# A change to a kernel

A Trainium2 kernel in raw Bass. Each change is traced through the code before it is run; then its result is given, and at the end why.

## The inputs

From the reference program:

~~~python
kernel_name = 'mk_gnn_resnorm_d2_gnn_r8_f34a00'
~~~

The reference program's inputs, by name, type and shape:

~~~text
x: float32 [3125, 1024]
src: int32 [50000]
dst: int32 [50000]
L0_gnn_W: float32 [1024, 1024]
L0_gnn_att_src: float32 [4, 256]
L0_gnn_att_dst: float32 [4, 256]
L0_gnn_bias: float32 [1024]
L1_gnn_rms_w: float32 [1024]
L1_gnn_W_down: float32 [1024, 256]
L1_gnn_Wl: float32 [256, 256]
L1_gnn_Wr: float32 [256, 256]
L1_gnn_att: float32 [4, 64]
L1_gnn_W_up: float32 [256, 1024]
~~~

## The kernel

This version passes the check below. Parts that the changes do not touch are left out, as marked.

~~~python
import concourse.bass as bass
from concourse import mybir
from contextlib import ExitStack
F32 = mybir.dt.float32
I32 = mybir.dt.int32
BF16 = mybir.dt.bfloat16
ALU = mybir.AluOpType
ACT = mybir.ActivationFunctionType
AX = mybir.AxisListType
P = 128
N, E, D, H, C = 3125, 50000, 1024, 4, 256
HID = 256
HD = HID // H
KD = D // P
KH = HID // P
NT = -(-N // P)
# ... lines 17 to 20 left out
NC = -(-E // P)
# ... lines 22 to 24 left out
U = 4
LOWT = BF16
WN = 64
NW = -(-N // WN)
NWP = 2 * NT
T = -(-(NC + NW - 1) // (2 * U)) * 2 * U
MISS = 4096.0
TB = T // NB
NG = T // U
NGC = -(-NC // U)
RINGC = 64
GU = 5
NU = NG // GU
LAG = 3
# ... lines 39 to 44 stand in the diff
BIG = 1e30
SLOPE = 0.2
# ... lines 47 to 52 left out
XLW = HID + H
XRW = HID + 2 * H
HS = HD + 2
def wait(eng, sem, value):
    if not isinstance(value, int) or value > 0:
        eng.wait_ge(sem, value)
class Chain:
    def __init__(self, eng, sem, per=0, base=0):
        self.eng, self.sem, self.per, self.base, self.k = eng, sem, per, base, 0
# ... lines 62 to 68 left out
def pipelined(eng, n, stages, ahead=4, ring=2, unroll=1, stops=()):
    last = n + max(lag for lag, _ in stages)
    first = ahead + -ahead % ring
    body = ring * unroll
    count = max(0, (n - first) // body)
    def turns(v0, v1):
        for v in range(v0, min(v1, last)):
            for lag, f in stages:
                t = v - lag
                if 0 <= t < n:
                    f(t, t % ring, t // ring)
    turns(0, first)
    at, end = first, first + count * body
    for stop, act in [*stops, (end, None)]:
        assert at <= stop <= end and (stop - first) % body == 0
        if stop > at:
            with eng.Fori(0, (stop - at) // body) as i:
                for par in range(body):
                    for lag, f in stages:
                        c = at + par - lag
                        f(body * i + c, c % ring, unroll * i + c // ring)
        at = stop
        if act:
            act()
    turns(end, last)
def bc(ap, shape):
    return ap.to_broadcast(shape)
class StepTiles:
    def __init__(self, eng, dtab, name, steps=U, tiles=NT):
        self.eng, self.dtab, self.steps, self.tiles = eng, dtab, steps, tiles
        self.regs = [eng.alloc_register(f"{name}_d{j}") for j in range(steps)]
    def load(self, g):
        self.eng.reg_load(self.regs, self.dtab[0:1, bass.ds(g * self.steps, self.steps)])
        return [self.eng.snap(r, min_val=0, max_val=self.tiles - 1) for r in self.regs]
class PoolGather:
    def __init__(self, pool, rows, bound):
        self.pool, self.bound, self.rows = pool, bound, rows
        pool.reg_mov(bound, rows - 1)
    def wait(self, sem, value):
        if isinstance(value, int) and value <= 0:
            return
        self.pool.wait_ge(sem, value)
        self.pool.reg_alu(self.bound, self.bound, self.rows - 1, ALU.min)
    def rows_of(self, out, table, idx):
        return self.pool.indirect_dma_start(out, None, table, bass.IndirectOffsetOnAxis(ap=idx, axis=0),
                                            bounds_check=self.bound, oob_is_err=False)
ROW = E // 125
EC = -(-E // P)
# ... lines 117 to 119 left out
def order_edges(nc, sem, psum, dst, src, dst_t, src_t, bound, load_weights, arena,
                constants):
    assert KEY_BLOCKS * KEYS == E and ROW * 125 == E
    with ExitStack() as ph:
        def sb(name, shape, dt=F32):
            return ph.enter_context(nc.sbuf_tensor("order_" + name, shape, dt))
# ... lines 126 to 136 left out
        edge = sb("edge", [P, EC])
# ... lines 138 to 245 left out
def gnn_kernel(nc, x, src, dst, w0, att_s, att_d, bias, rms_w, w_down, wl, wr, att1, w_up, out):
    dst_t = nc.dram_tensor("dst_ordered", (E,), I32, kind="Internal").ap()
    src_t = nc.dram_tensor("src_ordered", (E,), I32, kind="Internal").ap()
    edge_t = nc.dram_tensor("edge_table", (T, 4 * P), F32, kind="Internal").ap()
    local_t = nc.dram_tensor("local_dst", (T, P), BF16, kind="Internal").ap()
    low_t = nc.dram_tensor("src_low", (T, P), BF16, kind="Internal").ap()
# ... lines 252 to 258 stand in the diff
        return top.enter_context(nc.semaphore(name))
    setup_sems = []
# ... lines 261 to 266 stand in the diff
        ident = keep("ident", [P, P])
        iotar = keep("iotar", [P, P])
        pidx = keep("pidx", [P, 1])
        ldst = keep("ldst", [P, T])
        wdst = keep("wdst", [P, T])
        isrc = keep("isrc", [P, T], I32)
# ... lines 273 to 275 left out
        dtab, wtab, ctab, tick = tabs[0:1, :], tabs[32:33, :], tabs[64:65, :], tabs[96:97, :]
# ... lines 277 to 285 left out
        front = top.enter_context(ExitStack())
        w_sb = front.enter_context(nc.sbuf_tensor("w0_sb", [P, KD, D], F32))
        ga = front.enter_context(nc.sbuf_tensor("ga", [P, NGC * U, H], F32))
        nt0 = front.enter_context(nc.sbuf_tensor("nt0", [P, NT, PARTS, 2 * H], BF16))
        as0 = front.enter_context(nc.sbuf_tensor("as0", [P, NT, PARTS, H], BF16))
        chi = front.enter_context(nc.sbuf_tensor("chi", [P, NPICK, U], F32))
        xT_all = acc[:].rearrange("p t (k n) -> p t k n", k=KD)
        bound = nc.gpsimd.alloc_register("row_bound")
        psum = top.enter_context(nc.psum_tensor("banks", [P, 8, 512], F32))
# ... lines 295 to 300 stand in the diff
            gather = PoolGather(pool, N, bound)
            for p in turns:
                if p >= 2:
# ... lines 304 to 313 stand in the diff
                return ph.enter_context(nc.sbuf_tensor(name, shape, dt))
            w9f = w9[:].rearrange("p t n -> p (t n)")
            atts, attd = w9f[:, 0:D], w9f[:, D:2 * D]
            NJ = 4
            junk = w9f[:, 2 * D:2 * D + NJ * C].rearrange("p (j n) -> p j n", j=NJ)
            NPAIR = -(-NT // 2)
            GROUPS, COLS = 4, 32
            QUADS = [range(q, min(q + GROUPS, NPAIR)) for q in range(0, NPAIR, GROUPS)]
# ... lines 322 to 382 left out
            s_lt = setup_sem("s_ltst")
# ... lines 384 to 391 left out
            s_at = setup_sem("s_at")
            s_all = setup_sem("s_all")
            s_as = setup_sem("s_as")
            s_low = setup_sem("s_low")
            s_lowst = setup_sem("s_lowst")
            def load_weights(sp):
                sp.dma_start(atts, att_s.rearrange("h c -> (h c)").partition_broadcast(P)).then_inc(s_att, 16)
                sp.dma_start(attd, att_d.rearrange("h c -> (h c)").partition_broadcast(P)).then_inc(s_att, 16)
                for k in range(KD):
                    sp.dma_start(w_sb[:, k, :], w0[k * P:(k + 1) * P, :]).then_inc(s_w[k >= W_FIRST], 16)
# ... lines 402 to 723 left out
        rows = w_sb[:].rearrange("p (g j) n -> p g j n", g=2)
        with ExitStack() as ph:
            def sb(name, shape, dt=F32):
                return ph.enter_context(nc.sbuf_tensor(name, shape, dt))
            xp_st = sb("xp_st", [P, 2, D])
            bias_bc = sb("bias_bc", [P, D])
            lt = sb("lt_bc", [P, GU, U, P], BF16)
            onehot_t = sb("onehot_t", [P, 2, U, P], BF16)
# ... lines 732 to 739 left out
            KEPT = 12
# ... lines 741 to 760 stand in the diff
            s_ws = sem("scan_ws")
            nc.clear_and_free_semaphores(setup_sems)
            def pairs(eng, unit):
                for u in range(2):
                    unit(u, u, u)
                with eng.Fori(1, PICK_UNITS // 2) as pair:
# ... lines 767 to 770 left out
            with nc.Block() as block:
# ... lines 772 to 775 left out
                def _(sp):
                    sp.dma_start(bias_bc[:], bias.partition_broadcast(P)).then_inc(s_bias, 16)
# ... lines 778 to 832 left out
                def _(pe):
                    tiles = StepTiles(pe, dtab, "p1")
# ... lines 835 to 928 left out
                def _(dve):
# ... lines 930 to 933 left out
                    def onehots(g, i, s, m):
                        dve.wait_ge(s_lt[i], 16 * m + 16)
                        wait(dve, s_pg, g - 1)
                        nc.vector.tensor_scalar(onehot_t[:, s].rearrange("p j e -> p (j e)"),
                                                lt[:, i].rearrange("p j e -> p (j e)"), pidx[:], None,
                                                ALU.is_equal).then_inc(s_ot, 1)
# ... lines 940 to 1089 left out
                    last.then_inc(s_xe, 1)
                    scan.end(link.k)
        with ExitStack() as ph:
            def sb(name, shape, dt=F32):
                return ph.enter_context(nc.sbuf_tensor(name, shape, dt))
            rows_c = sb("rows0_c", [P, 1, U, D])
            slots = [rows[:, 0], rows[:, 1], rows_c[:, 0]]
            onehot = sb("onehot0", [P, 2, U, WN])
            wone = sb("wone", [P, 2, U, H, WN])
            accw = acc[:].rearrange("p t (w n) -> p (t w) n", w=2)
            s_o = sem("p2_o")
# ... lines 1101 to 1106 stand in the diff
                    nc.gpsimd.memset(acc[:, NU:NT, :], 0.0).then_inc(s_zero, 1)
                    gather = PoolGather(pool, N, bound)
                    for i in range(2):
                        gather.wait(s_xs[i], 16 * ((NT - 1) // 2))
                    gather.wait(s_last_xp, 32)
                    for i in range(T):
                        g, j = i // U, i % U
                        if i == 2 * U:
                            gather.wait(s_clr, 1)
                        gather.wait(s_mm, i - 3 * U + 1)
                        gather.rows_of(slots[g % 3][:, j, :], xp_t, isrc[:, i:i + 1]).then_inc(s_r[g % 3][j], 16)
                @block.scalar
                def _(act):
                    def weights(g, s, m):
                        s = s % 2
                        act.wait_ge(s_o, g + 1)
                        for j in range(U):
                            wait(act, s_mm, (g - 2) * U + j + 1)
                            for h in range(H):
                                last = nc.scalar.activation(wone[:, s, j, h, :], onehot[:, s, j, :], ACT.Copy,
                                                            scale=w9[:, bass.ds(g * U + j, 1), h:h + 1].rearrange("p a b -> p (a b)"))
# ... lines 1128 to 1149 left out
                def _(dve):
                    tiles = StepTiles(dve, wtab, "p2", U, NW)
# ... lines 1152 to 1184 left out
        with ExitStack() as ph:
            def sb(name, shape, dt=F32):
                return ph.enter_context(nc.sbuf_tensor(name, shape, dt))
            zn = sb("zn", [P, NT, W9])
            wd = sb("wd", [P, KD, HID])
            rmsw = sb("rmsw", [P, KD])
            wlr = sb("wlr", [P, KH, 2 * XLW])
            att_bc = sb("att_bc", [P, HID])
# ... lines 1193 to 1196 left out
            eps = sb("eps", [P, 2])
            xpt = sb("xpt", [P, 3, D])
            xin = sb("xin5", [P, 3, D])
            g0 = w9[:].rearrange("p t n -> p (t n)")[:, 0:3 * D].rearrange("p (s n) -> p s n", s=3)
            y = sb("y", [P, 3, D])
            xT = sb("xT5", [P, 2, KD, P])
            st = sb("st5", [P, 2, 12])
            mv = sb("mv", [P, 2, 2])
            mark = sb("mark5", [P, 1])
            sd = sb("sd", [P, 2])
            rs = sb("rs", [P, 2, 2])
            ss = sb("ss", [P, 2])
            sr = sb("sr", [P, 2])
            rr = sb("rr", [P, 2])
            hd = sb("hd", [P, 2, HID])
            hT = sb("hT", [P, 2, KH, P])
            xls = sb("xls", [P, 2, XLW])
            tmp2 = sb("tmp52", [P, HID])
            relu_part = sb("relu_part", [P, H])
# ... lines 1216 to 1235 stand in the diff
                    def store_x1(t, s, m):
                        s2, m2, s3, m3 = slots(s, m)
                        order.wait(S["x1"], t + 1)
                        pool.dma_start(x1_t[bass.ds(t * P, P), :], y[:, s3, :]).then_inc(s_x1s[s3], 16)
                    def store_xl(t, s, m):
                        s2, m2, s3, m3 = slots(s, m)
                        order.wait(S["sf"], t + 1)
                        pool.dma_start(xl_t[bass.ds(t * P, P), :], xls[:, s2, 0:XLW]).then_inc(s_xls[s2], 16)
                    pipelined(pool, NT, [(3, store_x1), (6, store_xl)], AHEAD, 6)
                @block.sync
                def _(sp):
                    def load_sums(t, s, m):
                        s2, m2, s3, m3 = slots(s, m)
                        wait(sp, S["mv"], t - 2)
# ... lines 1250 to 1252 left out
                                             accw[WN * a:WN * (a + 1), bass.ds(2 * t + b, 1), :]
                                             .rearrange("p a n -> p (a n)")).then_inc(s_g[s3], 16)
# ... lines 1255 to 1277 stand in the diff
                    for s in range(2):
# ... lines 1279 to 1287 stand in the diff
                            last = nc.scalar.activation(
                                g0[:, s3, h * C:(h + 1) * C], g0[:, s3, h * C:(h + 1) * C], ACT.Copy,
                                scale=rz[:, bass.ds(t, 1), h:h + 1].rearrange("p a n -> p (a n)"))
                        last.then_inc(S["y0"], 1)
                    def deviation(t, s, m):
                        s2, m2, s3, m3 = slots(s, m)
                        act.wait_ge(S["mv"], t + 1)
                        nc.scalar.activation(sd[:, s2:s2 + 1], mv[:, s2, 1:2], ACT.Sqrt, bias=eps[:, 0:1])                          .then_inc(S["sd"], 1)
                    def normalise(t, s, m):
                        s2, m2, s3, m3 = slots(s, m)
                        act.wait_ge(S["rs"], t + 1)
                        nc.scalar.activation(y[:, s3, :], y[:, s3, :], ACT.Identity, bias=rs[:, s2, 1:2],
                                             scale=rs[:, s2, 0:1]).then_inc(S["x1"], 1)
                        act.wait_ge(S["E"], t + 1)
# ... lines 1302 to 1307 stand in the diff
                                             psum[:, 2 * s2:2 * s2 + 2].rearrange("p a b -> p (a b)"),
                                             ACT.Copy).then_inc(S["xT"], 1)
                    def take_hT(t, s, m):
                        s2, m2, s3, m3 = slots(s, m)
                        act.wait_ge(S["ht"], t + 1)
                        wait(act, S["lr"], t - 1)
                        nc.scalar.activation(hT[:, s2].rearrange("p k n -> p (k n)"), psum[:, 5, 0:HID],
                                             ACT.Copy).then_inc(S["hT"], 1)
                    def take_xlr(t, s, m):
                        s2, m2, s3, m3 = slots(s, m)
                        act.wait_ge(S["lr"], t + 1)
                        wait(act, S["sf"], t - 1)
                        wait(act, s_xls[s2], 16 * m2)
                        nc.scalar.activation(xls[:, s2, :], psum[:, 6, 0:XLW], ACT.Copy).then_inc(S["xlr"], 1)
                        nc.scalar.activation(xr[:, bass.ds(t, 1), 0:XLW].rearrange("p a n -> p (a n)"),
                                             psum[:, 7, 0:XLW], ACT.Copy).then_inc(S["xlr"], 1)
                    pipelined(act, NT, [(5, take_hT), (6, take_xlr), (3, normalise), (3, take_xT), (2, deviation),
                                        (0, divide)], AHEAD, 6)
                @block.tensor
                def _(pe):
                    for b in range(2):
                        last = nc.tensor.matmul(psum[WN * b:WN * (b + 1), 0, 0:NT * W9], ident[:, 0:WN],
# ... lines 1330 to 1336 stand in the diff
                        wait(pe, S["xT"], t - 1)
                        for k in range(KD):
                            last = nc.tensor.transpose(psum[:, 2 * s2 + k // 4, (k % 4) * P:(k % 4 + 1) * P],
                                                       y[:, s3, k * P:(k + 1) * P], ident[:])
                        last.then_inc(S["tr"], 1)
# ... lines 1342 to 1347 stand in the diff
                                                    start=(k == 0), stop=(k == KD - 1))
                        last.then_inc(S["hp"], 1)
                    def transposes_h(t, s, m):
                        s2, m2, s3, m3 = slots(s, m)
                        pe.wait_ge(S["hd"], t + 1)
                        wait(pe, S["hT"], t)
                        for k in range(KH):
                            last = nc.tensor.transpose(psum[:, 5, k * P:(k + 1) * P], hd[:, s2, k * P:(k + 1) * P], ident[:])
                        last.then_inc(S["ht"], 1)
                    def left_right(t, s, m):
                        s2, m2, s3, m3 = slots(s, m)
                        pe.wait_ge(S["hT"], t + 1)
                        if isinstance(t, int) and t == 0:
                            pe.wait_ge(S["wd"], 2)
                        wait(pe, S["xlr"], 2 * t)
# ... lines 1363 to 1367 left out
                        last.then_inc(S["lr"], 1)
                    pipelined(pe, NT, [(5, transposes_h), (4, down), (3, transposes), (5, left_right)], AHEAD, 6)
                @block.vector
                def _(dve):
                    sums = Chain(dve, sem("n_zc"))
                    dve.wait_ge(S["zt"], 1)
                    sums(nc.vector.tensor_copy(zn[:].rearrange("p t n -> p (t n)"), psum[:, 0, 0:NT * W9]))
# ... lines 1375 to 1387 stand in the diff
                        for k in range(KH):
                            for i in range(2):
                                for h in range(H):
                                    n = (k * 2 + i) * H + h
                                    w_cols = i * XLW + h * HD
# ... lines 1393 to 1396 left out
                        last.then_inc(S["wd"], 1)
                    def combine(t, s, m):
# ... lines 1399 to 1418 left out
                    def factors(t, s, m):
# ... lines 1420 to 1423 left out
                        nc.vector.tensor_scalar(rs[:, s2, 1:2], mv[:, s2, 0:1], rs[:, s2, 0:1], -1.0, ALU.mult, ALU.mult)                            .then_inc(S["rs"], 1)
                        nc.vector.tensor_scalar(ss[:, s2:s2 + 1], mv[:, s2, 1:2], rs[:, s2, 0:1], rs[:, s2, 0:1],
                                                ALU.mult, ALU.mult).then_inc(S["E"], 1)
                    def rms(t, s, m):
# ... lines 1428 to 1430 left out
                    def scale_h(t, s, m):
# ... lines 1432 to 1435 left out
                        nc.vector.tensor_scalar(hd[:, s2, :], psum[:, 4, 0:HID], rr[:, s2:s2 + 1], None, ALU.mult)                            .then_inc(S["hd"], 1)
                    linkS = Chain(dve, sem("n_sfc"), 3)
                    def self_logit(t, s, m):
# ... lines 1439 to 1441 left out
                        dve.wait_ge(S["xlr"], 2 * t + 2)
                        wait(dve, S["sf"], t)
                        linkS(nc.vector.tensor_tensor(tmp2[:], xls[:, s2, 0:HID], xrt[:, 0:HID], ALU.add))
                        nc.vector.tensor_tensor(both[:], xls[:, s2, HID:XLW], xrt[:, HID:XLW], ALU.add)
                        linkS(nc.vector.scalar_tensor_tensor(out=tmp2[:], in0=tmp2[:], scalar=0.0, in1=att_relu[:],
                                                             op0=ALU.max, op1=ALU.mult))
# ... lines 1448 to 1454 stand in the diff
        scan_buf = scan_rows.enter_context(nc.sbuf_tensor("scan_buf", [P, 4 * SCAN], F32))
        v, sv, fw, bw = (scan_buf[0:TB, i * SCAN:(i + 1) * SCAN].rearrange("p (b h e) -> p b h e", b=NB, h=H) for i in range(4))
# ... lines 1457 to 1459 left out
        with ExitStack() as ph:
            def sb(name, shape, dt=F32):
                return ph.enter_context(nc.sbuf_tensor(name, shape, dt))
# ... lines 1463 to 1475 stand in the diff
            s_fetched, s_ot, s_pg, s_pr, s_sc, s_pd, s_pt, s_lg = (
                sem("q_" + n) for n in "fetched ot pg pr sc pd pt lg".split())
            PE_STOPS = [n + 3 + -(n + 3) % 4 for n in block_end]
            OLDEST = (NW - 1) // U
            with nc.Block() as block:
                @block.gpsimd
                def _(pool):
                    gather = PoolGather(pool, N, bound)
                    for g in range(NGC + 2):
                        if g >= 2:
                            gather.wait(s_r[g % 2], 64 * (g // 2))
                            gather.wait(s_fetched, g - 2)
                            nc.gpsimd.memset(tick[:, g - 2:g - 1], 0).then_inc(s_fetched, 1)
                        if g < NGC:
                            old = g - RINGC // U
                            if old >= 0:
                                gather.wait(s_xe[(old + OLDEST) % 4], 64 * ((old + OLDEST) // 4 + 1))
                                gather.wait(s_pg, old + OLDEST + 1)
                            for c in range(g * U, (g + 1) * U):
# ... lines 1495 to 1557 stand in the diff
                        for j in range(U):
                            nc.tensor.matmul(psum[:, 4 * s2 + j, 0:XRW], onehot_t[:, s2, j, :],
                                             xr[:, bass.ds(ds[j], 1), :].rearrange("p a n -> p (a n)"),
                                             start=True, stop=False)
                        pe.wait_ge(s_fetched, done)
# ... lines 1563 to 1566 left out
                        last.then_inc(s_pg, 1)
                    def transpose_logits(b):
                        pe.wait_ge(s_lg, block_end[b])
# ... lines 1570 to 1576 left out
                        pe.wait_ge(scan["sv"], scan.base["sv"] + b + 1)
                    pipelined(pe, NG, [(0, group)], 12, unroll=2,
# ... lines 1579 to 1593 stand in the diff
                        nc.vector.scalar_tensor_tensor(out=prod[:, s], in0=psum[:, 4 * s:4 * s + 4, 0:HID], scalar=0.0,
                                                       in1=bc(att_relu[:].unsqueeze(1), [P, U, HID]),
# ... lines 1596 to 1598 left out
                                                op=ALU.add, axis=AX.X).then_inc(s_pt, 1)
# ... lines 1600 to 1605 stand in the diff
                        nc.vector.tensor_tensor(v[:, b].rearrange("p (k h) e -> p k h e", k=2),
# ... lines 1607 to 1616 left out
                    def join(b):
# ... lines 1618 to 1629 stand in the diff
        wu = accf[:, SUMS0 + 2 * SUMS:][:, 0:KH * D].rearrange("p (k n) -> p k n", k=KH)
        xl_in = accf[:, 0:NWP * P].rearrange("p (w n) -> p w n", n=P)
        x1_in = accf[:, NT * D - 2 * D:].rearrange("p (s n) -> p s n", s=2)
        assert SUMS0 + 2 * SUMS + KH * D <= NT * D - 2 * D
        s_last = [sem("f_" + n) for n in ("wu", "xl")]
        s_x1 = [sem(f"f_x1{i}") for i in range(2)]
        with ExitStack() as ph:
            def sb(name, shape, dt=F32):
# ... lines 1638 to 1644 stand in the diff
                             xe_t.rearrange("(g a) p n -> g a p n", a=2)[bass.ds(g, 1)]
# ... lines 1646 to 1669 left out
            with nc.Block() as block:
                @block.sync
                def _(sp):
                    def load(g, s, m):
                        if isinstance(g, int) and g < FIRST:
                            return
                        wait(sp, s_ma, (g - 2) * U2)
                        wait(sp, s_mp, g - 2)
                        load_rows(sp, g, s)
# ... lines 1679 to 1693 left out
                def _(act):
                    def weights(g, s, m):
# ... lines 1696 to 1701 left out
                        for j in range(U2):
                            for h in range(POOL_HEADS, H):
                                last = nc.scalar.activation(
                                    msg[:, s, j, h, 0:HD], rows[:, r, j, h * HD:(h + 1) * HD], ACT.Copy,
                                    scale=w9[:, bass.ds(g * U2 + j, 1), h:h + 1].rearrange("p a b -> p (a b)"))
# ... lines 1707 to 1759 left out
        with ExitStack() as ph:
            def sb(name, shape, dt=F32):
                return ph.enter_context(nc.sbuf_tensor(name, shape, dt))
# ... lines 1763 to 1775 left out
            F = {n: sem("f_" + n) for n in "z eps zc own_w own_e own g tr gT up s mv sd D rs o".split()}
# ... lines 1777 to 1914 left out
def weigh_edges(nc, scan, tag, psum, w9, ident, isfirst, rs_f, rs_b, lead, pen, any_f, any_b, sums,
                first_rows, buffers, early, s_vd):
    with ExitStack() as ph:
        def sb(name, shape, dt=F32):
            return ph.enter_context(nc.sbuf_tensor(f"{tag}_{name}", shape, dt))
# ... lines 1920 to 2032 left out
def kernel(**inputs):
# ... lines 2034 to 2039 left out
    for name in _INS:
        a = np.ascontiguousarray(inputs[name])
        arrays["in_" + name] = a
        args.append(nc.dram_tensor("in_" + name, a.shape, mybir.dt.from_np(a.dtype), kind="ExternalInput").ap())
# ... lines 2044 to 2047 left out
~~~

## The check

Each version is built for the chip and then run in the instruction-level simulator with its race detector on. The run must end, and the outputs must be finite and agree with the reference within bounds. A version can fail by a data race, a semaphore race, a deadlock, NaN or inf, wrong values, a read of memory that it has not written, or a refusal by the build. The simulator fills memory that was never written with NaN and refuses most reads of bytes that still belong to an earlier tile. The race detector takes semaphore waits and drains, with what follows from them, as order. Queue order serves between TensorE's matmuls and transposes, except in the row-tile case below; on another engine it does not order a compute instruction's write after an earlier compute instruction's read, whatever the distance. It also counts as data races, when nothing orders them, two engines on one PSUM bank and 32-partition quadrant, reads included; two matmuls from different row tiles of one tiling mode into one bank and quadrant; and two Pool instructions in which different Q7 cores both read or both write the same 16 partitions, the cores being counted from each operand's start partition. A wait on an engine's compute instruction covers its earlier compute instructions. Most reads of SBUF or PSUM bytes last written under another tensor's name are refused, padding included.

## Change 1, to the kernel above

~~~diff
--- before.py
+++ after.py
@@ -39,6 +39,7 @@
 PICKS = (2, 4)
 PICK_UNITS = NGC // GU
 PICKED = [q for q in range(PICK_UNITS * GU) if q % GU in PICKS]
+APART = 256
 FETCHED = [q for q in range(NGC) if q not in PICKED]
 NPICK = len(PICKED)
 NO_DST = 8191
@@ -252,7 +253,7 @@
     as_t = nc.dram_tensor("a_src_table", (NP, H), F32, kind="Internal").ap()
     xp_t = nc.dram_tensor("xp_table", ((NT - 1) * P + WN, D), F32, kind="Internal").ap()
     x1_t = nc.dram_tensor("x1_table", (NP, D), F32, kind="Internal").ap()
-    xe_t = nc.dram_tensor("edge_rows", (NG, P, U * XLW), F32, kind="Internal").ap()
+    xe_t = nc.dram_tensor("edge_rows", (NG, P, U * HID), F32, kind="Internal").ap()
     xl_t = nc.dram_tensor("xl_table", (NP, XLW), F32, kind="Internal").ap()
     top = ExitStack()
     def sem(name):
@@ -261,6 +262,10 @@
     def setup_sem(name):
         setup_sems.append(nc.alloc_semaphore(name=name))
         return setup_sems[-1]
+    first_sems = []
+    def first_sem(name):
+        first_sems.append(nc.alloc_semaphore(name=name))
+        return first_sems[-1]
     with top:
         def keep(name, shape, dt=F32):
             return top.enter_context(nc.sbuf_tensor(name, shape, dt))
@@ -295,6 +300,8 @@
         s_xp = sem("p1_xp")
         s_ga = [sem(f"p1_ga{i}") for i in range(2)]
         s_fetched = sem("p1_fetched")
+        s_apart = sem("p1_apart")
+        apart = front.enter_context(nc.sbuf_tensor("apart", [P, APART], F32))
         EARLY = 1
         FIRST_K = 4
         def fetch_sources(pool, turns):
@@ -304,10 +311,15 @@
                     gather.wait(s_ga[p % 2], 64 * (p // 2))
                     q = FETCHED[p - 2]
                     gather.wait(s_fetched, q)
+                    gather.wait(s_apart, min(p, len(FETCHED)) * U)
                     nc.gpsimd.memset(tick[:, q:q + 1], 0).then_inc(s_fetched, 2 if q + 1 in PICKED else 1)
                 if p < len(FETCHED):
                     for c in range(FETCHED[p] * U, (FETCHED[p] + 1) * U):
                         gather.rows_of(ga[:, c, :], as_t, csrc[:, c:c + 1]).then_inc(s_ga[p % 2], 16)
+                        spaced = p * U + c % U
+                        gather.wait(s_apart, spaced)
+                        gather.wait(s_fetched, FETCHED[p - 1] if c % U == 0 and p >= 2 else 0)
+                        nc.gpsimd.memset(apart[:], 0.0).then_inc(s_apart, 1)
             return gather
         with ExitStack() as ph:
             def sb(name, shape, dt=F32):
@@ -741,20 +753,20 @@
             v, sv, fw, bw = (acc[0:TB, KEPT + 2 * i:KEPT + 2 * i + 2, :].rearrange("p t (b h e) -> p (t b) h e", b=2, h=H)
                              for i in range(4))
             assert NB == 4 and KEPT + 8 < NU and GU * NU == NG
-            s_bias = sem("p1_bias")
+            s_bias = first_sem("p1_bias")
             s_xe = sem("p1_xe")
             s_xs = [sem(f"p1_xs{i}") for i in range(2)]
-            s_lt = [sem(f"p1_lt{i}") for i in range(GU)]
-            s_low = [sem(f"p1_low{i}") for i in range(2)]
-            s_ot = sem("p1_ot")
-            s_pg = sem("p1_pg")
-            s_at = sem("p1_at")
-            s_es = sem("p1_es")
-            s_lg = sem("p1_lg")
-            s_hl = sem("p1_onehot_low")
-            s_hp = sem("p1_looked_up")
-            s_hm = sem("p1_chosen")
-            s_hd = sem("p1_picked")
+            s_lt = [first_sem(f"p1_lt{i}") for i in range(GU)]
+            s_low = [first_sem(f"p1_low{i}") for i in range(2)]
+            s_ot = first_sem("p1_ot")
+            s_pg = first_sem("p1_pg")
+            s_at = first_sem("p1_at")
+            s_es = first_sem("p1_es")
+            s_lg = first_sem("p1_lg")
+            s_hl = first_sem("p1_onehot_low")
+            s_hp = first_sem("p1_looked_up")
+            s_hm = first_sem("p1_chosen")
+            s_hd = first_sem("p1_picked")
             s_vd = sem("scan_v")
             s_ts = sem("scan_self")
             s_wv = sem("scan_wv")
@@ -1101,6 +1113,7 @@
             s_pa = sem("p2_pa")
             s_mm = sem("p2_mm")
             s_acc = sem("p2_acc")
+            nc.clear_and_free_semaphores(first_sems)
             with nc.Block() as block:
                 @block.gpsimd
                 def _(pool):
@@ -1216,20 +1229,19 @@
             both = sb("both", [P, H])
             att_lin = w9[:].rearrange("p t n -> p (t n)")[:, 3 * D:3 * D + HID]
             att_relu = sb("att_relu", [P, HID])
-            names = "ldw clr zt z wd y0 B mv sd D rs x1 E sr rr tr xT hp hd ht hT lr xlr sf att".split()
+            names = "ldw ldd clr zt z wd y0 B mv sd D rs x1 E sr rr tr xT hp hd ht hT lr xlr sf att".split()
             S = {n: sem("n_" + n) for n in names}
             s_ld = [sem(f"n_ld{i}") for i in range(3)]
             s_g = [sem(f"n_g{i}") for i in range(3)]
             s_x1s = [sem(f"n_x1s{i}") for i in range(3)]
             s_xls = [sem(f"n_xls{i}") for i in range(2)]
-            N_LDW = 3 + KH * 2
+            N_LDW = 1 + KH * 2
             AHEAD = 12
             def slots(s, m):
                 return s % 2, 3 * m + s // 2, s % 3, 2 * m + s // 3
             with nc.Block() as block:
                 @block.gpsimd
                 def _(pool):
-                    nc.gpsimd.memset(xin[:], 0.0).then_inc(S["clr"], 1)
                     nc.gpsimd.memset(eps[:, 0:1], LN_EPS).then_inc(S["clr"], 1)
                     nc.gpsimd.memset(eps[:, 1:2], RMS_EPS).then_inc(S["clr"], 1)
                     order = PoolGather(pool, N, bound)
@@ -1255,23 +1267,17 @@
                     def load(t, s, m):
                         s2, m2, s3, m3 = slots(s, m)
                         wait(sp, S["mv"], t - 2)
-                        if isinstance(t, int) and t == 0:
-                            sp.wait_ge(S["clr"], 1)
                         rows, xp_rows = (N_LAST, WN) if isinstance(t, int) and t == NT - 1 else (P, P)
                         sp.dma_start(xpt[0:xp_rows, s3, :], xp_t[bass.ds(t * P, xp_rows), :]).then_inc(s_ld[s3], 16)
                         for r0, r1 in LAST_PARTS if rows == N_LAST else ((0, P),):
                             sp.dma_start(xin[r0:r1, s3, :], x[bass.ds(t * P + r0, r1 - r0), :]).then_inc(s_ld[s3], 16)
-                    def load_weights(t, s, m):
-                        if not isinstance(t, int) or t:
+                    def load_down(t, s, m):
+                        if not isinstance(t, int) or t != 1:
                             return
                         with nc.allow_non_contiguous_dma(reason="rms weights by rows of W_down, once"):
-                            sp.dma_start(rmsw[:], rms_w.rearrange("(k p) -> p k", p=P)).then_inc(S["ldw"], 16)
-                        sp.dma_start(wd[:], w_down.rearrange("(k p) n -> p k n", p=P)).then_inc(S["ldw"], 16)
-                        sp.dma_start(att_bc[:], att1.rearrange("h c -> (h c)").partition_broadcast(P)).then_inc(S["ldw"], 16)
-                        for k in range(KH):
-                            sp.dma_start(wlr[:, k, 0:HID], wl[k * P:(k + 1) * P, :]).then_inc(S["ldw"], 16)
-                            sp.dma_start(wlr[:, k, XLW:XLW + HID], wr[k * P:(k + 1) * P, :]).then_inc(S["ldw"], 16)
-                    pipelined(sp, NT, [(0, load_sums), (0, load), (0, load_weights)],
+                            sp.dma_start(rmsw[:], rms_w.rearrange("(k p) -> p k", p=P)).then_inc(S["ldd"], 16)
+                        sp.dma_start(wd[:], w_down.rearrange("(k p) n -> p k n", p=P)).then_inc(S["ldd"], 16)
+                    pipelined(sp, NT, [(0, load_sums), (0, load), (0, load_down)],
                               AHEAD, 6)
                     for s in range(3):
                         sp.wait_ge(s_x1s[s], 16 * ((NT + 2 - s) // 3))
@@ -1279,9 +1285,18 @@
                         sp.wait_ge(s_xls[s], 16 * ((NT + 1 - s) // 2))
                 @block.scalar
                 def _(act):
+                    act.dma_start(att_bc[:], att1.rearrange("h c -> (h c)").partition_broadcast(P)).then_inc(S["ldw"], 16)
+                    for k in range(KH):
+                        act.dma_start(wlr[:, k, 0:HID], wl[k * P:(k + 1) * P, :]).then_inc(S["ldw"], 16)
+                        act.dma_start(wlr[:, k, XLW:XLW + HID], wr[k * P:(k + 1) * P, :]).then_inc(S["ldw"], 16)
+                    act.wait_ge(S["clr"], 2)
+                    nc.scalar.activation(sd[:, 0:1], eps[:, 0:1], ACT.Sqrt)
                     act.wait_ge(S["z"], 1)
-                    act.wait_ge(S["clr"], 3)
                     def divide(t, s, m):
+                        if isinstance(t, int) and t == 2:
+                            return
+                        scale_sums(t, s, m)
+                    def scale_sums(t, s, m):
                         s2, m2, s3, m3 = slots(s, m)
                         act.wait_ge(s_g[s3], 64 * m3 + 64)
                         for h in range(H):
@@ -1302,6 +1317,8 @@
                         nc.scalar.activation(sr[:, s2:s2 + 1], ss[:, s2:s2 + 1], ACT.Sqrt, bias=eps[:, 1:2])                          .then_inc(S["sr"], 1)
                     def take_xT(t, s, m):
                         s2, m2, s3, m3 = slots(s, m)
+                        if isinstance(t, int) and t == 0:
+                            scale_sums(2, 2, 0)
                         act.wait_ge(S["tr"], t + 1)
                         wait(act, S["hp"], t - 1)
                         nc.scalar.activation(xT[:, s2].rearrange("p k n -> p (k n)"),
@@ -1330,7 +1347,6 @@
                                                 zacc[:, b::2, :], start=True, stop=True)
                     last.then_inc(S["zt"], 1)
                     pe.wait_ge(S["z"], 1)
-                    pe.wait_ge(S["wd"], 1)
                     def transposes(t, s, m):
                         s2, m2, s3, m3 = slots(s, m)
                         pe.wait_ge(S["x1"], t + 1)
@@ -1342,6 +1358,8 @@
                     def down(t, s, m):
                         s2, m2, s3, m3 = slots(s, m)
                         pe.wait_ge(S["xT"], t + 1)
+                        if isinstance(t, int) and t == 0:
+                            pe.wait_ge(S["wd"], 1)
                         wait(pe, S["hd"], t)
                         for k in range(KD):
                             last = nc.tensor.matmul(psum[:, 4, 0:HID], xT[:, s2, k, :], wd[:, k, :],
@@ -1375,13 +1393,17 @@
                     divisor(nc, sums, zn[:], noself, wself, rz, sw, 0.0).then_inc(S["z"], 1)
                     linkB = Chain(dve, S["B"], 3)
                     linkD = Chain(dve, S["D"], 1)
+                    def prepare_down(t, s, m):
+                        if not isinstance(t, int) or t != 0:
+                            return
+                        dve.wait_ge(S["ldd"], 32)
+                        for k in range(KD):
+                            last = nc.vector.tensor_scalar(wd[:, k, :], wd[:, k, :], rmsw[:, k:k + 1], None, ALU.mult)
+                        last.then_inc(S["wd"], 1)
                     def prepare(t, s, m):
                         if not isinstance(t, int) or t != 1:
                             return
                         dve.wait_ge(S["ldw"], 16 * N_LDW)
-                        for k in range(KD):
-                            last = nc.vector.tensor_scalar(wd[:, k, :], wd[:, k, :], rmsw[:, k:k + 1], None, ALU.mult)
-                        last.then_inc(S["wd"], 1)
                         nc.vector.tensor_scalar(att_lin, att_bc[:], SLOPE, None, ALU.mult)
                         nc.vector.tensor_scalar(att_relu[:], att_bc[:], 1.0 - SLOPE, None, ALU.mult).then_inc(S["att"], 1)
                         dve.wait_ge(S["att"], 1)
@@ -1448,7 +1470,7 @@
                         linkS(nc.vector.tensor_reduce(out=relu_part[:], in_=tmp2[:].rearrange("p (h c) -> p h c", h=H),
                                                       op=ALU.add, axis=AX.X))
                         nc.vector.tensor_tensor(xrt[:, XLW:XRW], relu_part[:], both[:], ALU.add).then_inc(S["sf"], 1)
-                    pipelined(dve, NT, [(3, factors), (2, combine), (2, prepare), (4, scale_h), (6, self_logit), (3, rms)],
+                    pipelined(dve, NT, [(3, factors), (3, prepare_down), (2, combine), (2, prepare), (4, scale_h), (6, self_logit), (3, rms)],
                               AHEAD, 6)
         SCAN = NB * H * P
         scan_rows = top.enter_context(ExitStack())
@@ -1463,13 +1485,19 @@
             LTR = 4
             att_bc = sb("att_bc6", [P, HID])
             lt = sb("lt6", [P, LTR, U, P], BF16)
+            gtab = sb("gtab6", [1, NG, 3 * U], I32)
             onehot_t = sb("onehot_t6", [P, 2, U, P])
+            away = sb("away6", [P, U * P])
+            edge = sb("edge6", [P, 2])
             assert NT * D - RINGC * XLW >= NT * XRW
             rows = accf[:, NT * D - RINGC * XLW:NT * D].rearrange("p (c n) -> p c n", n=XLW)
             prod = sb("prod6", [P, 2, U, HID])
             part = sb("part6", [P, 2, U, H])
             att_relu = sb("att_relu6", [P, HID])
             s_att = sem("q_att")
+            s_ab = sem("q_ab")
+            s_edge = sem("q_edge")
+            s_tab = sem("q_tab")
             s_lt = [sem(f"q_lt{i}") for i in range(LTR)]
             s_r = [sem(f"q_r{i}") for i in range(2)]
             s_xe = [sem(f"q_xe{i}") for i in range(4)]
@@ -1495,63 +1523,56 @@
                                 gather.rows_of(rows[:, c % RINGC, :], xl_t, csrc[:, c:c + 1]).then_inc(s_r[g % 2], 16)
                 @block.sync
                 def _(sp):
-                    chunks = StepTiles(sp, ctab, "q1_s", U, NGC * U)
-                    slot = [sp.alloc_register(f"q1_sslot{j}") for j in range(U)]
-                    last_group = sp.alloc_register("q1_slast")
-                    group_of = sp.alloc_register("q1_slast_bounded")
-                    def store_rows(g, s, m):
-                        cs = chunks.load(g)
-                        for j in range(U):
-                            sp.reg_alu(slot[j], chunks.regs[j], RINGC - 1, ALU.bitwise_and)
-                        ss = [sp.snap(r, min_val=0, max_val=RINGC - 1) for r in slot]
-                        sp.reg_alu(last_group, chunks.regs[U - 1], 2, ALU.logical_shift_right)
-                        sp.reg_alu(group_of, last_group, 0, ALU.max)
-                        sp.wait_ge(s_fetched, sp.snap(group_of, min_val=0, max_val=NGC - 1) + 1)
-                        wait(sp, s_xe[s], 64 * m)
-                        for j in range(U):
-                            sp.dma_start(xe_t[bass.ds(g, 1), :, j * XLW:(j + 1) * XLW].rearrange("a p n -> p (a n)"),
-                                         rows[:, bass.ds(ss[j], 1), :].rearrange("p a n -> p (a n)")).then_inc(s_xe[s], 16)
-                    pipelined(sp, NG, [(0, store_rows)], 4, 4)
+                    def load(g, s, m):
+                        wait(sp, s_ot, g - (LTR - 1))
+                        sp.dma_start(lt[:, s].rearrange("p j e -> p (j e)"),
+                                     local_t[bass.ds(g * U, U), :].rearrange("j e -> (j e)").partition_broadcast(P))\
+                          .then_inc(s_lt[s], 16)
+                    pipelined(sp, NG, [(0, load)], 4, 4)
                     for i in range(4):
                         sp.wait_ge(s_xe[i], 64 * (-(-(NG - i) // 4)))
                 @block.scalar
                 def _(act):
                     act.dma_start(att_bc[:], att1.rearrange("h c -> (h c)").partition_broadcast(P)).then_inc(s_att, 16)
-                    def load(g, s, m):
-                        wait(act, s_ot, g - (LTR - 1))
-                        act.dma_start(lt[:, s].rearrange("p j e -> p (j e)"),
-                                      local_t[bass.ds(g * U, U), :].rearrange("j e -> (j e)").partition_broadcast(P))\
-                           .then_inc(s_lt[s], 16)
-                    def next_load(g, s, m):
-                        if not isinstance(g, int) or g >= LTR:
-                            load(g, s, m)
+                    entry = [act.alloc_register(f"q1_s{j}") for j in range(U)]
+                    act.wait_ge(s_tab, 1)
+                    def store_rows(g, s, m):
+                        act.reg_load(entry, gtab[0:1, bass.ds(g, 1), U:2 * U].rearrange("p a n -> p (a n)"))
+                        ss = [act.snap(r, min_val=0, max_val=RINGC - 1) for r in entry]
+                        wait(act, s_xe[s], 64 * m)
+                        for j in range(U):
+                            act.dma_start(xe_t[bass.ds(g, 1), :, j * HID:(j + 1) * HID].rearrange("a p n -> p (a n)"),
+                                          rows[:, bass.ds(ss[j], 1), 0:HID].rearrange("p a n -> p (a n)")).then_inc(s_xe[s], 16)
                     def self_logits(g, s, m):
                         s2 = s % 2
                         act.wait_ge(s_pg, g + 1)
                         nc.scalar.activation(w9[:, bass.ds(g * U, U), 0:2 * H], psum[:, 4 * s2:4 * s2 + 4, HID:XRW],
                                              ACT.Copy).then_inc(s_sc, 1)
-                    for g in range(LTR):
-                        load(g, g, 0)
+                    def onehots(g, s, m):
+                        act.wait_ge(s_lt[s], 16 * m + 16)
+                        wait(act, s_ot, g)
+                        nc.scalar.activation(away[:], lt[:, s].rearrange("p j e -> p (j e)"), ACT.Abs,
+                                             bias=edge[:, 0:1]).then_inc(s_ab, 1)
+                        act.wait_ge(s_ab, g + 1)
+                        wait(act, s_pg, g - 1)
+                        nc.scalar.activation(onehot_t[:, s % 2].rearrange("p j e -> p (j e)"), away[:], ACT.Relu,
+                                             bias=edge[:, 1:2], scale=-1.0).then_inc(s_ot, 1)
+                    act.wait_ge(s_edge, 2)
                     def take_self(b):
                         act.wait_ge(scan["t1"], scan.base["t1"] + b + 1)
                         nc.scalar.activation(sv[:, b].rearrange("p (k h) e -> p k (h e)", k=2), psum[0:TB, 2:4, 0:2 * P], ACT.Copy).then_inc(scan["sv"], 1)
-                    pipelined(act, NG, [(0, next_load), (LTR, self_logits)], 2 * LTR, LTR,
+                    pipelined(act, NG, [(LTR, self_logits), (LTR, store_rows), (2, onehots)], 2 * LTR, LTR,
                               stops=[(n + LTR, lambda b=b: take_self(b)) for b, n in enumerate(PE_STOPS)])
                 @block.tensor
                 def _(pe):
-                    tiles = StepTiles(pe, dtab, "q1")
-                    chunks = StepTiles(pe, ctab, "q1_c", U, NGC * U)
-                    slot = [pe.alloc_register(f"q1_slot{j}") for j in range(U)]
-                    last_group = pe.alloc_register("q1_last")
+                    entry = [pe.alloc_register(f"q1_{j}") for j in range(2 * U + 1)]
+                    pe.wait_ge(s_tab, 1)
                     group_of = pe.alloc_register("q1_last_bounded")
                     def group(g, s2, m):
-                        ds = tiles.load(g)
-                        cs = chunks.load(g)
-                        for j in range(U):
-                            pe.reg_alu(slot[j], chunks.regs[j], RINGC - 1, ALU.bitwise_and)
-                        ss = [pe.snap(r, min_val=0, max_val=RINGC - 1) for r in slot]
-                        pe.reg_alu(last_group, chunks.regs[U - 1], 2, ALU.logical_shift_right)
-                        pe.reg_alu(group_of, last_group, 0, ALU.max)
+                        pe.reg_load(entry, gtab[0:1, bass.ds(g, 1), 0:2 * U + 1].rearrange("p a n -> p (a n)"))
+                        ds = [pe.snap(r, min_val=0, max_val=NT - 1) for r in entry[:U]]
+                        ss = [pe.snap(r, min_val=0, max_val=RINGC - 1) for r in entry[U:2 * U]]
+                        pe.reg_alu(group_of, entry[2 * U], 0, ALU.max)
                         done = pe.snap(group_of, min_val=0, max_val=NGC - 1) + 1
                         pe.wait_ge(s_ot, g + 1)
                         wait(pe, s_pd, g - 1)
@@ -1579,15 +1600,6 @@
                               stops=[(n, lambda b=b: transpose_logits(b)) for b, n in enumerate(PE_STOPS)])
                 @block.vector
                 def _(dve):
-                    def onehots(g, s, m):
-                        dve.wait_ge(s_lt[s], 16 * m + 16)
-                        wait(dve, s_pg, g - 1)
-                        nc.vector.tensor_scalar(onehot_t[:, s % 2].rearrange("p j e -> p (j e)"),
-                                                lt[:, s].rearrange("p j e -> p (j e)"), pidx[:], None,
-                                                ALU.is_equal).then_inc(s_ot, 1)
-                    def next_onehots(g, s, m):
-                        if not isinstance(g, int) or g >= 2:
-                            onehots(g, s, m)
                     def reduce(g, s, m):
                         s = s % 2
                         dve.wait_ge(s_sc, g + 1)
@@ -1600,6 +1612,12 @@
                         dve.wait_ge(s_pt, g + 1)
                         logits = w9[:, bass.ds(g * U, U), 0:H]
                         nc.vector.tensor_tensor(logits, logits, part[:, s], ALU.add).then_inc(s_lg, 1)
+                    nc.vector.tensor_copy(gtab[:, :, 0:U], dtab.rearrange("p (g j) -> p g j", j=U))
+                    nc.vector.tensor_scalar(gtab[:, :, U:2 * U], ctab.rearrange("p (g j) -> p g j", j=U), RINGC - 1, None,
+                                            ALU.bitwise_and)
+                    nc.vector.tensor_scalar(gtab[:, :, 2 * U:2 * U + 1],
+                                            ctab.rearrange("p (g j) -> p g j", j=U)[:, :, U - 1:U], 2, None,
+                                            ALU.logical_shift_right).then_inc(s_tab, 1)
                     link = Chain(dve, sem("l1_scan_chain"))
                     def take_logits(b):
                         dve.wait_ge(scan["t1"], scan.base["t1"] + b + 1)
@@ -1618,12 +1636,12 @@
                         link(nc.vector.tensor_tensor(fw[:, b], fw[:, b], bw[:, b], ALU.max))
                         dve.wait_ge(scan["sv"], scan.base["sv"] + b + 1)
                         link(nc.vector.tensor_tensor(fw[:, b], fw[:, b], sv[:, b], ALU.max))
-                    for g in range(2):
-                        onehots(g, g, 0)
+                    nc.vector.tensor_scalar(edge[:, 0:1], pidx[:], -1.0, None, ALU.mult).then_inc(s_edge, 1)
+                    nc.vector.memset(edge[:, 1:2], 1.0).then_inc(s_edge, 1)
                     dve.wait_ge(s_att, 16)
                     nc.vector.tensor_scalar(att_relu[:], att_bc[:], 1.0 - SLOPE, None, ALU.mult).then_inc(s_pr, 1)
                     dve.wait_ge(s_pr, 1)
-                    pipelined(dve, NG, [(0, next_onehots), (1, reduce)], 4, LTR,
+                    pipelined(dve, NG, [(1, reduce)], 4, LTR,
                               stops=[stop for b, n in enumerate(PE_STOPS) for stop in (
                                   (n, lambda b=b: take_logits(b)), (n + 4, lambda b=b: scan_heads(b, 0)),
                                   (n + 8, lambda b=b: scan_heads(b, 2)), (n + 12, lambda b=b: join(b)))])
@@ -1638,7 +1656,7 @@
                 return ph.enter_context(nc.sbuf_tensor(name, shape, dt))
             U2 = 2 * U
             NG2 = T // U2
-            rows = sb("rows8", [P, 3, U2, XLW])
+            rows = sb("rows8", [P, 3, U2, HID])
             s_r = [sem(f"r_r{i}") for i in range(3)]
             def load_rows(sp, g, s):
                 sp.dma_start(rows[:, s].rearrange("p (a j) n -> p a (j n)", a=2),
~~~

### Trace

1. Hunks in order.
 - `APART = 256`; `xe_t` shrinks to `(NG, P, U * HID)`; `first_sems` is a new list.
 - `s_apart` and `apart` [P,256] are new, `apart` in `front`. `fetch_sources` gains a memset and waits after each gather.
 - Phase 1 semaphores `s_bias`, `s_lt`, `s_low`, `s_ot` to `s_hd` become `first_sem`, cleared and freed before the phase 2 Block.
 - Phase 5: `ldd` added, `N_LDW` is 1+2*2=5, the `xin` memset is gone, and weight loads are split between sync and scalar. There is a warm-up Sqrt, tile 2's division moves, and the PE wait on `wd` moves to `down`. `prepare_down` is new.
 - Phase 6: `gtab`, `away`, `edge`, `s_ab`, `s_edge`, `s_tab` are new. Stores move to scalar, loads to sync, one-hots to scalar, index arithmetic to vector.
 - Phase 8 `rows` narrows to HID.

2. Pool spacing. NC=391 chunks (50000/128), NGC=98, PICK_UNITS=19, so 38 groups are picked and FETCHED has 60. Each gather adds one memset with `gather.wait(s_apart, spaced)`, where spaced = 4p + c%4 is exactly the number of earlier memsets. The write-after-write on `apart` is therefore ordered by a wait. The tick memset waits for `min(p, 60) * U`: p=2 gives 8, and p=60 and 61 give 240, the total. All reachable.

3. Can `gather.wait(s_fetched, FETCHED[p - 1] ...)` hang? FETCHED starts 0,1,3,5,6,8. At p=2 tick q=0 adds 1 and the wait is for FETCHED[1]=1. At p=3, q=1 adds 2 (group 2 is picked): value 3, wait FETCHED[2]=3. At p=4, q=3 adds 2: 5, wait 5. At the tail, q=93 adds 2 to reach 95, which is FETCHED[57]. The values match.

4. Freed semaphores. The clear stands between the phase 1 and phase 2 Blocks, the same place in the flow as `clear_and_free_semaphores(setup_sems)`. Printed phase 2 waits use `s_xs`, `s_last_xp`, `s_clr`, `s_mm`, `s_o`, `s_r`, `s_zero`, none in the list. Phase 6 rebinds `s_ot`, `s_pg`, `s_lg`, `s_lt`. Phase 1's remaining waits and much of phase 2 are left out, so the printed lines show no late user.

5. Removed `xin` clear. Tile 24 has 3125-3072=53 rows in slot 24%3=0. Does `combine` read rows 53 to 127 as NaN? Slot 0 was filled over all 128 rows by tiles 0,3,...,21, under the same name. Those bytes are written, and `wait(sp, S["mv"], 22)` still orders the reload. `clr` now totals 2 and scalar waits for 2. No printed line waits for 3.

6. Warm-up: `activation(sd[:, 0:1], eps[:, 0:1], ACT.Sqrt)` reads eps after `clr` 2. `deviation(0)` rewrites `sd[:, 0:1]`. Is that pair ordered? `deviation(0)` waits `mv` 1, and `mv` needs the divided sums of tile 0 signalled by `y0`, which is a later scalar instruction than the warm-up. A wait on it covers the earlier one. The `y0` wait itself is in omitted `combine` lines.

7. Tile 2's division. Scalar turn 2 skips it. Turn 3 runs normalise(0), take_xT(0) with `scale_sums(2, 2, 0)`, deviation(1), divide(3). `y0` still rises in order 0,1,2,3. slots(2,0) gives s3=2, m3=0, so it waits `s_g[2]` 64, whose load has `wait(sp, S["mv"], 0)`, none. Does normalise(0) need tile 2? It needs `rs` 1 from factors(0) at vector turn 3, before combine(2) at turn 4. No cycle.

8. Weights. Scalar issues 1+4=5 DMAs into `ldw`, and vector waits 80. Sync issues 2 DMAs into `ldd` at t=1, and vector waits 32. Vector turn 3 order is factors(0), prepare_down(0), combine(1), prepare(1), so `wd` becomes 1 from the down weights and 2 from the left/right weights. `down(0)` waits 1 and `left_right(0)` waits 2. The 1 cannot be met by the wrong increment because both come from one engine in that order. Sync issues t=1 with no wait on vector, so vector is not blocked.

9. `gtab`. T=440, NG=110. Writes are vector copies at partition 0 and single-input operations from partition 64 to 0; none has two tensor inputs, so the quadrant hazard in the Trainium skill's Vector page does not arise. Bitwise operations pass raw bits, so `& 63` and `>> 2` are exact. `s_tab` is on the last, and scalar and PE wait 1 before `reg_load`. PE loads 9 registers: U tiles, U slots, one group. Columns 0:4, 4:8, 8 match the writes. The width of `tabs` is left out; the table loads by g*U up to 440 need at least T columns.

10. One-hots on scalar. away = |lt - pidx|, then Relu(1 - away): equality gives 1, any other integer gives 0, and a large pad gives 0. lt is bf16 with exact small integers. `edge` is complete at `s_edge` 2. `away` is one buffer: its read is guarded by `s_ab` g+1 and its rewrite by `s_ot` g. `onehot_t` slot reuse waits `s_pg` g-1, so group g-2 is consumed. `lt` slot reuse on sync waits `s_ot` g-3, so onehots(g-4) and the `away` write before it have finished.

11. Does moving stores to scalar close a cycle? Turn v does self_logits(v-4), store(v-4), onehots(v-2). For group 20: the one-hot is at turn 22, after self_logits(18), which needs PE group 18. PE 20 needs reduce(18), fed by that self_logits. It also needs `s_fetched` at most 21, so the Pool tick at iteration 22. That follows iteration 21, which waits for store(17), issued in turn 21 and needing PE 17. Every dependency goes backwards.

12. Stops: at PE stop n (a multiple of 4), PE waits `sv` from take_self before scalar turn n+4. Scalar turn n+3 needs self_logits(n-1) and onehots(n+1), which waits `s_pg` n. Groups below n are issued already. `s_lg` of block_end needs scalar turn block_end+3, at most n. It closes.

13. The store no longer waits on `s_fetched`. Are the gathered rows ordered? Same turn, `act.wait_ge(s_pg, g + 1)` waits on a matmul issued after `pe.wait_ge(s_fetched, done)`, and that tick follows the `s_r` wait. The order is transitive. Each `s_xe[s]` takes 64 per group after `wait(act, s_xe[s], 64 * m)`, so no partial mix. Ring reuse on Pool still waits `s_xe` and `s_pg`, and sync still waits all totals at the end.

14. Narrowed rows: each store writes j*256 to (j+1)*256 of 1024 columns and phase 8 loads (j n) = 4*256. The printed message read `h * HD` ends at 256. Consistent.

15. Space. Phase 6 adds 5280+2048+8 bytes. Its printed tensors with `scan_buf` come to about 58.7 KB, against about 67.7 KB in phase 5 on the same base; `weigh_edges` buffers are left out. `apart` adds 1 KiB to a total that cannot be formed.

16. Ranking: no printed line yields a fault. The riskiest new access is scalar's store DMA reading `rows` without `s_fetched`, closed by `act.wait_ge(s_pg, g + 1)`. Residual risk lies in the unseen users of freed semaphores, the table width and space. The forecast is that the version passes.

Verdict before the run: it passes the check (chance of passing: 83 in 100).

### Result

The version passed the check. It also gave the right result on a Trainium2 chip.

## Why change 1 passed

A near version failed with a semaphore race:

~~~text
SemaphoreRace: SP (I-3131) increments semaphore 105:p1_bias from 0 to 16 but is not ordered after Pool (I-1646), which cleared it: on hardware the increment may land before that and be discarded.
~~~

From that version to this one:

~~~diff
--- before.py
+++ after.py
@@ -754,5 +754,4 @@
                              for i in range(4))
             assert NB == 4 and KEPT + 8 < NU and GU * NU == NG
-            nc.clear_and_free_semaphores(setup_sems)
             s_bias = first_sem("p1_bias")
             s_xe = sem("p1_xe")
@@ -773,4 +772,5 @@
             s_wv = sem("scan_wv")
             s_ws = sem("scan_ws")
+            nc.clear_and_free_semaphores(setup_sems)
             def pairs(eng, unit):
                 for u in range(2):
@@ -1107,5 +1107,4 @@
             rows_c = sb("rows0_c", [P, 1, U, D])
             slots = [rows[:, 0], rows[:, 1], rows_c[:, 0]]
-            nc.clear_and_free_semaphores(first_sems)
             onehot = sb("onehot0", [P, 2, U, WN])
             wone = sb("wone", [P, 2, U, H, WN])
@@ -1115,4 +1114,5 @@
             s_mm = sem("p2_mm")
             s_acc = sem("p2_acc")
+            nc.clear_and_free_semaphores(first_sems)
             with nc.Block() as block:
                 @block.gpsimd
~~~

The easiest break was in recycling semaphores. A freed semaphore can be given to the next name, and the new owner's first increment must be ordered after Pool's clear.

The near version called `nc.clear_and_free_semaphores(setup_sems)` just before `s_bias = first_sem("p1_bias")`. The message names SP (I-3131) raising `p1_bias` from 0 to 16, unordered after Pool (I-1646), which cleared it. So `p1_bias` held a semaphore that had just been cleared. SP's DMA `sp.dma_start(bias_bc[:], ...)` is likely that increment, as it opens the Block with no wait.

Here the clear follows `s_ws = sem("scan_ws")`. All names of that list are allocated while the setup semaphores are still held, so none of them can take a cleared one. The new `nc.clear_and_free_semaphores(first_sems)` likewise follows `s_acc = sem("p2_acc")`; in the near version it preceded at least `s_mm` and `s_acc`. What that earlier place alone would do is not run.

The rule comes from the message: an increment not ordered after the clear may land first and be discarded. That a free makes the number available again is inferred from the message and the diff.

The trace in hindsight. The forecast was right. Step 4 came nearest to the deciding point, but it looked only for late users of the freed semaphores. It did not ask whether names allocated after the clear could reuse them, which is what the near version failed on; the positions after `s_ws` and `s_acc` close it. Step 4 lists `s_r` and `s_zero` among the printed phase 2 waits, while the printed phase 2 lines only raise them. Steps 4, 6, 9 and 15 rested partly on left-out lines: phase 1's remaining waits, `combine`, the width of `tabs`, and the space total. The pass settles for the check that no late user of a freed semaphore races, that the tables are wide enough and that the tensors fit; the right result on the chip was reported separately.

To carry over. When a change clears and frees semaphores between Blocks, check for late users of the old names and also which names are allocated after the free: an engine that increments one of those at once must be ordered after the clear.
